# A change to a kernel

A Trainium2 kernel in Tile for eight cores. Each change is traced through the code before it is run; then its result is given, and at the end why.

## The inputs

From the reference program:

~~~python
kernel_name = 'mk_adaln_d1_jaxref_r8_1b26e7'
~~~

The reference program's inputs, by name, type and shape, before any split over the cores:

~~~text
L0_attn_x: bfloat16 [8, 1024, 128]
L0_attn_ln1_w: bfloat16 [6, 128]
L0_attn_ln1_b: bfloat16 [6, 128]
L0_attn_wq: bfloat16 [6, 128, 128]
L0_attn_wk: bfloat16 [6, 128, 128]
L0_attn_wv: bfloat16 [6, 128, 128]
L0_attn_wo: bfloat16 [6, 128, 128]
L0_attn_bo: bfloat16 [6, 128]
L0_attn_ln2_w: bfloat16 [6, 128]
L0_attn_ln2_b: bfloat16 [6, 128]
L0_attn_w1: bfloat16 [6, 128, 512]
L0_attn_w2: bfloat16 [6, 512, 128]
L0_ffn_w_gate: bfloat16 [352, 128]
L0_ffn_w_up: bfloat16 [352, 128]
L0_ffn_w_down: bfloat16 [128, 352]
L0_c: bfloat16 [8, 128]
L0_wmod: bfloat16 [128, 768]
~~~

## The kernel

This version passes the check below.

~~~python
from types import SimpleNamespace
import numpy as np
from concourse import mybir
F32 = mybir.dt.float32
F16 = mybir.dt.float16
BF16 = mybir.dt.bfloat16
I32 = mybir.dt.int32
F32R = mybir.dt.float32r
I16 = mybir.dt.int16
AF = mybir.ActivationFunctionType
OP = mybir.AluOpType
AX = mybir.AxisListType
ALL = ("core_a", "core_b", "hbm")
DEPTH = 6
LN_EPS = 1e-5
def input_shard_spec():
    return {"L0_attn_x": (ALL, None, None), "L0_c": (ALL, None)}
def _consts():
    ident = np.eye(128, dtype=np.float32)
    mask = np.kron(np.eye(8, dtype=np.float32), np.ones((16, 16), np.float32))
    c32 = np.concatenate([ident, mask], axis=1)
    cen = ident - np.float32(1.0 / 128.0)
    c16 = np.concatenate([ident, cen], axis=1).astype(np.float16)
    return c32, c16
def kernel(tc, ins, outs):
    nc = tc.nc
    V, S, G, T = nc.vector, nc.scalar, nc.gpsimd, nc.tensor
    ET = mybir.EngineType
    out = outs[0]
    x_in, c_in = ins["L0_attn_x"], ins["L0_c"]
    c32_np, c16_np = _consts()
    c32_d = nc.inline_tensor(c32_np, name="c32")
    c16_d = nc.inline_tensor(c16_np, name="c16")
    with (
        tc.sbuf_pool(name="const", bufs=1) as cp,
        tc.sbuf_pool(name="work", bufs=2) as wp,
        tc.sbuf_pool(name="wq", bufs=1) as wp1,
        tc.sbuf_pool(name="small", bufs=4) as sp,
        tc.psum_pool(name="res", bufs=1) as rp,
        tc.psum_pool(name="tp", bufs=2) as tpp,
        tc.psum_pool(name="gp", bufs=1) as gpp,
        tc.psum_pool(name="mm", bufs=3) as mp,
    ):
        def mm(out_, lhsT, rhs, start=True, stop=True):
            T.matmul(out_, lhsT, rhs, start=start, stop=stop, skip_group_check=True)
        c32 = cp.tile([128, 256], F32, name="c32s")
        c16 = cp.tile([128, 256], F16, name="c16s")
        x0 = cp.tile([128, 8, 128], BF16, name="x0")
        rows = cp.tile([30, 128], BF16, name="rows")
        wqkv = cp.tile([128, DEPTH, 3, 128], BF16, name="wqkv")
        wo_b = cp.tile([128, DEPTH, 128], BF16, name="wo_b")
        w1 = cp.tile([128, DEPTH, 512], BF16, name="w1")
        w2 = cp.tile([128, DEPTH, 4, 128], BF16, name="w2")
        wmod = cp.tile([128, 768], BF16, name="wmod")
        wf_b = cp.tile([128, 1120], BF16, name="wf_b")
        xv = x_in[0].rearrange("(p j) d -> p j d", p=128)
        crow = cp.tile([1, 128], BF16, name="crow")
        def lw(n, l0, l1):
            return ins["L0_attn_" + n][l0:l1].rearrange("l p d -> p l d")
        S.dma_start(out=crow[:], in_=c_in[:, :])
        S.dma_start(out=wmod[:, 0:256], in_=ins["L0_wmod"][:, 0:256])
        S.preload_act_table_set("natural_log_exp_and_others")
        S.dma_start(out=c16[:], in_=c16_d[:, :])
        S.dma_start(out=wmod[:, 256:768], in_=ins["L0_wmod"][:, 256:768])
        for i, n in enumerate(("ln1_w", "ln1_b", "ln2_w", "ln2_b", "bo")):
            G.dma_start(out=rows[6 * i:6 * i + 6, :], in_=ins["L0_attn_" + n][:, :])
        nc.sync.dma_start(out=x0[:, 0:4], in_=xv[:, 0:4])
        nc.sync.dma_start(out=x0[:, 4:8], in_=xv[:, 4:8])
        nc.sync.dma_start(out=c32[:], in_=c32_d[:, :])
        for i, n in ((1, "wk"), (0, "wq"), (2, "wv")):
            nc.sync.dma_start(out=wqkv[:, :, i], in_=lw(n, 0, 6))
        for l0, l1 in ((0, 1), (1, 6)):
            nc.sync.dma_start(out=w1[:, l0:l1], in_=lw("w1", l0, l1))
            nc.sync.dma_start(out=w2[:, l0:l1], in_=ins["L0_attn_w2"][l0:l1].rearrange("l (c p) d -> p l c d", p=128))
            if l0 == 0:
                nc.sync.dma_start(out=wo_b[:], in_=lw("wo", 0, 6))
        for i, n in enumerate(("w_gate", "w_up")):
            w = ins["L0_ffn_" + n]
            G.memset(wf_b[96:128, 384 * i + 256:384 * i + 384], 0.0)
            nc.sync.dma_start(out=wf_b[:, 384 * i:384 * i + 256].rearrange("p (c d) -> p c d", c=2),
                              in_=w[0:256, :].rearrange("(c p) d -> p c d", p=128))
            nc.sync.dma_start(out=wf_b[0:96, 384 * i + 256:384 * i + 384], in_=w[256:352, :])
        nc.sync.dma_start(out=wf_b[:, 768:1120], in_=ins["L0_ffn_w_down"][:, :])
        id32, mask = c32[:, 0:128], c32[:, 128:256]
        id16, cen = c16[:, 0:128], c16[:, 128:256]
        eps = cp.tile([128, 1], F32, name="eps")
        V.memset(eps[:], LN_EPS)
        ones_r = cp.tile([128, 128], F32, name="ones_r")
        V.memset(ones_r[:], 1.0)
        ones_b = cp.tile([128, 1], BF16, name="ones_b")
        V.memset(ones_b[:], 1.0)
        onesb2 = cp.tile([128, 128], BF16, name="onesb2")
        V.memset(onesb2[:], 1.0)
        rows16 = cp.tile([30, 128], F32, name="rows16")
        vec = cp.tile([128, 31], F32, name="vec")
        vecb = cp.tile([128, 31], BF16, name="vecb")
        idb = cp.tile([128, 128], BF16, name="idb")
        mask_r = cp.tile([128, 128], F32R, name="mask_r")
        cen_r = cp.tile([128, 128], F32R, name="cen_r")
        wo = cp.tile([128, DEPTH, 128], F32R, name="wo")
        w99 = cp.tile([128, DEPTH], F32, name="w99")
        bias = cp.tile([128, DEPTH, 6], F32, name="bias")
        wqk = cp.tile([128, DEPTH, 2, 128], F16, name="wqk")
        wv = cp.tile([128, DEPTH, 128], F32R, name="wv")
        w1f = cp.tile([128, DEPTH, 512], F16, name="w1f")
        w12 = cp.tile([128, DEPTH, 128], F16, name="w12")
        cc = cp.tile([128, DEPTH, 128], F32, name="cc")
        fb = cp.tile([128, DEPTH, 128], BF16, name="fb")
        def prep(l):
            t = {}
            def pool_a():
                t["sa"] = wp.tile([128, 384], F32R, name="sa")
                G.tensor_scalar(t["sa"][:], wqkv[:, l].rearrange("p a b -> p (a b)"), vec[:, 1 + l:2 + l], 1.0, OP.mult, OP.mult)
                t["bob"] = wp.tile([128, 128], BF16, name="bob")
                G.tensor_copy(t["bob"][:], vecb[:, 25 + l:26 + l].to_broadcast([128, 128]))
            def pool_b():
                t["s1"] = wp.tile([128, 512], F16, name="s1")
                G.tensor_scalar(t["s1"][:], w1[:, l], w99[:, l:l + 1], 1.0, OP.mult, OP.mult)
            def qkv_mm():
                t["pa"] = ps = mp.tile([128, 512], F32, tag="mm", name="pa")
                mm(ps[:, 0:384], cen_r[:], t["sa"][:])
                mm(ps[:, 384:385], wqkv[:, l, 0], vecb[:, 7 + l:8 + l])
                mm(ps[:, 385:386], wqkv[:, l, 2], vecb[:, 7 + l:8 + l])
                for c in range(4):
                    mm(ps[:, 386 + c:387 + c], w1[:, l, 128 * c:128 * c + 128], vecb[:, 19 + l:20 + l])
            def qk_ev():
                S.copy(wqk[:, l].rearrange("p a b -> p (a b)"), t["pa"][:, 0:256])
            def v_ev():
                ps = t["pa"]
                S.copy(bias[:, l], ps[:, 384:390])
                S.copy(wv[:, l], ps[:, 256:384])
                G.tensor_scalar(bias[:, l, 2:6], bias[:, l, 2:6], 0.99, 1.0, OP.mult, OP.mult)
                t["bv"] = wp.tile([128, 128], F32R, name="bv")
                G.tensor_copy(t["bv"][:], bias[:, l, 1:2].to_broadcast([128, 128]))
                t["cb"] = wp.tile([128, 4, 128], F16, name="cb")
                G.tensor_copy(t["cb"][:], bias[:, l, 2:6].unsqueeze(2).to_broadcast([128, 4, 128]))
            def w1_mm():
                t["pb"] = mp.tile([128, 512], F32, tag="mm", name="pb")
                mm(t["pb"][:], cen, t["s1"][:])
            def w1_ev():
                S.copy(w1f[:, l], t["pb"][:])
            def w1t_mm():
                t["pc"] = mp.tile([128, 1024], F16, tag="mm", name="pc")
                for c in range(4):
                    T.transpose(t["pc"][:, 128 * c:128 * c + 128], w1f[:, l, 128 * c:128 * c + 128], id16)
            def w1t_ev():
                t["w1T"] = wp.tile([128, 512], F16, name="w1T")
                S.copy(t["w1T"][:], t["pc"][:, 0:512])
            def w2_mm():
                t["pd"] = ps = gpp.tile([128, 512], F32, tag="g", name="pd")
                for c in range(4):
                    mm(ps[:, 0:128], t["w1T"][:, 128 * c:128 * c + 128], w2[:, l, c], c == 0, c == 3)
                for c in range(4):
                    mm(ps[:, 128:256], t["cb"][:, c], w2[:, l, c], c == 0, c == 3)
                mm(ps[:, 256:384], t["bv"][:], wo[:, l], True, False)
                mm(ps[:, 256:384], t["bob"][:], idb[:], False, True)
            def cc_ev():
                V.tensor_scalar(cc[:, l], t["pd"][:, 256:384], 0.125, None, OP.mult)
            def w12_ev():
                V.tensor_scalar(w12[:, l], t["pd"][:, 0:128], 0.01 / 0.99, None, OP.mult)
            def fb_ev():
                V.tensor_scalar(fb[:, l], t["pd"][:, 128:256], 0.01 / 0.99 / 128, None, OP.mult)
            def everything():
                for f in (pool_a, pool_b, qkv_mm, qk_ev, v_ev, w1_mm, w1_ev, w1t_mm, w1t_ev, w2_mm, cc_ev, w12_ev, fb_ev):
                    f()
            return SimpleNamespace(**{k: v for k, v in locals().items() if callable(v)})
        def moments(src, n):
            st = sp.tile([128, n, 6], F32, name="st")
            mv = sp.tile([128, n, 2], F32, name="mv")
            for j in range(n):
                V.bn_stats(st[:, j], src(j))
            for j in range(n):
                V.bn_aggr(mv[:, j], st[:, j])
            return mv
        def stats(src, n):
            mv = moments(src, n)
            return mv, rstd(mv, n)
        def rstd(mv, n):
            lnv = sp.tile([128, n], F32, name="lnv")
            S.activation(lnv[:], mv[:, :, 1], AF.Ln, bias=eps[:, 0:1])
            r = sp.tile([128, n], F32, name="r")
            S.activation(r[:], lnv[:], AF.Exp, scale=-0.5)
            return r
        def norm_act(dst, src, mv, r, n):
            nmr = sp.tile([128, n], F32, name="nmr")
            V.scalar_tensor_tensor(nmr[:], mv[:, :, 0], -1.0, r[:], OP.mult, OP.mult)
            for j in range(n):
                S.activation(dst(j), src(j), AF.Identity, bias=nmr[:, j:j + 1], scale=r[:, j:j + 1])
        res = [rp.tile([128, 4, 128], F32, name=f"res{h}") for h in range(2)]
        mod = cp.tile([128, 6, 128], F32, name="mod")
        sgb = cp.tile([128, 128], F16, name="sgb")
        hx = cp.tile([128, 8, 128], F32, name="hx")
        mv0, r0 = {}, {}
        def x0_stats(h):
            mv0[h] = moments(lambda j: x0[:, 4 * h + j], 4)
        def modulation():
            cps = mp.tile([128, 512], F32, tag="mm", name="cps")
            mm(cps[:, 0:1], crow[:], ones_b[0:1, :])
            V.tensor_copy(vec[:, 0:1], cps[:, 0:1])
            sg = cp.tile([128, 3], F32, name="sg")
            S.activation(sg[:, 0:1], vec[:, 0:1], AF.Exp, scale=-1.0)
            S.activation(sg[:, 1:2], sg[:, 0:1], AF.Ln, bias=1.0)
            S.activation(sg[:, 2:3], sg[:, 1:2], AF.Exp, scale=-1.0)
            return sg
        def modulation2(sg):
            V.tensor_scalar(sgb[:], ones_r[:], sg[:, 2:3], vec[:, 0:1], OP.mult, OP.mult)
            mps = mp.tile([128, 512], F32, tag="mm", name="mps")
            mm(mps[:, 0:128], sgb[:], wmod[:, 128:256])
            V.tensor_scalar(mod[:, 1], mps[:, 0:128], 1.0, None, OP.add)
            seed_sa()
        def seed_sa():
            for h in range(2):
                mm(res[h][:], sgb[:], wmod[:, 0:128].unsqueeze(1).to_broadcast([128, 4, 128]), True, True)
        def h_a(h):
            norm_act(lambda j: hx[:, 4 * h + j], lambda j: x0[:, 4 * h + j], mv0[h], r0[h], 4)
        def h_b(h):
            hb = hx[:, 4 * h:4 * h + 4]
            V.tensor_tensor(hb, hb, mod[:, 1].unsqueeze(1).to_broadcast([128, 4, 128]), OP.mult)
            V.tensor_tensor(res[h][:], res[h][:], hb, OP.add)
        def vectors():
            V.tensor_copy(rows16[:], rows[:])
            vps = gpp.tile([128, 512], F32, tag="g", name="vps")
            T.transpose(vps[:, 0:30], rows16[:], id32[0:30, 0:30])
            V.tensor_copy(vec[:, 1:31], vps[:, 0:30])
            V.tensor_copy(vecb[:, 1:31], vec[:, 1:31])
        def pool_consts():
            G.tensor_copy(cen_r[:], cen)
            G.tensor_copy(mask_r[:], mask)
            G.tensor_copy(idb[:], id16)
            G.tensor_scalar(w99[:], vec[:, 13:19], 0.99, 1.0, OP.mult, OP.mult)
        preps = [prep(l) for l in range(DEPTH)]
        def ln_T(nm):
            y = wp.tile([128, 8, 128], F16, name="y" + nm)
            yT = wp.tile([128, 8, 128], F16, name="yT" + nm)
            def half(h):
                for p in range(2):
                    a = 4 * h + 2 * p
                    src = res[h][:, 2 * p:2 * p + 2]
                    _, r = stats(lambda j: src[:, j], 2)
                    V.tensor_tensor(y[:, a:a + 2], src, r[:].unsqueeze(2).to_broadcast([128, 2, 128]), OP.mult)
                    tp = tpp.tile([128, 2, 128], F16, tag="tp", name="tp" + nm)
                    for j in range(2):
                        T.transpose(tp[:, j], y[:, a + j], id16)
                    V.tensor_copy(yT[:, a:a + 2], tp[:])
            return y, yT, half
        class LN:
            def __init__(self, nm):
                self.nm = nm
                self.y = [wp.tile([128, 4, 128], F16, name=f"y{nm}{h}") for h in range(2)]
                self.yT = [wp.tile([128, 4, 128], F16, name=f"yT{nm}{h}") for h in range(2)]
                self.r, self.tp, self.mv = {}, {}, {}
            def src(self, p):
                return res[p // 2][:, 2 * (p % 2):2 * (p % 2) + 2]
            def st(self, p, rs=True):
                self.mv[p] = moments(lambda j: self.src(p)[:, j], 2)
                if rs:
                    self.rs(p)
            def rs(self, p):
                self.r[p] = rstd(self.mv[p], 2)
            def tt(self, p):
                y = self.y[p // 2][:, 2 * (p % 2):2 * (p % 2) + 2]
                V.tensor_tensor(y, self.src(p), self.r[p][:].unsqueeze(2).to_broadcast([128, 2, 128]), OP.mult)
                tp = tpp.tile([128, 2, 128], F16, tag="tp", name="tp" + self.nm)
                for j in range(2):
                    T.transpose(tp[:, j], y[:, j], id16)
                self.tp[p] = tp
            def ev(self, p, act):
                (S.copy if act else V.tensor_copy)(self.yT[p // 2][:, 2 * (p % 2):2 * (p % 2) + 2], self.tp[p][:])
        def warm(n):
            t = mp.tile([128, 512], F32, tag="mm", name="warm")
            for _ in range(n):
                mm(t[:], id16, w1f[:, 0])
        def ln1_start(N):
            N.st(0)
            N.st(1)
        def ln1_mid(N):
            N.tt(0)
            N.tt(1)
            N.ev(0, True)
            N.ev(1, True)
        def attn(l, N, fill):
            ek = [wp.tile([128, 4, 128], BF16, name=f"ek{h}") for h in range(2)]
            qp, eq, sps, lns, lne, qs = {}, {}, {}, {}, {}, {}
            def k_mm(h):
                kp = mp.tile([128, 4, 128], F32, tag="mm", name="kp")
                for j in range(4):
                    mm(kp[:, j], N.yT[h][:, j], wqk[:, l, 1])
                S.activation(ek[h][:], kp[:], AF.Exp)
            def q_mm(h):
                qp[h] = mp.tile([128, 4, 128], F32, tag="mm", name="qps")
                mm(qp[h][:], wqk[:, l, 0], N.yT[h][:])
            def q_exp(h):
                eq[h] = wp.tile([128, 4, 128], F32R, name="eq")
                S.activation(eq[h][:], qp[h][:], AF.Exp, bias=bias[:, l, 0:1])
            def q_sum(h):
                sps[h] = tpp.tile([128, 512], F32, tag="tp", name="sps")
                mm(sps[h][:], mask_r[:], eq[h][:])
            def q_inv(h):
                lns[h] = wp.tile([128, 512], F32, name="lns")
                S.activation(lns[h][:], sps[h][:], AF.Ln)
                lne[h] = wp.tile([128, 4, 128], F32, name="lne")
                S.activation(lne[h][:].rearrange("p a b -> p (a b)"), lns[h][:], AF.Exp, scale=-1.0)
            def q_fin(h):
                qs[h] = wp.tile([128, 4, 128], F16, name="qs")
                V.tensor_tensor(qs[h][:], eq[h][:], lne[h][:], OP.mult)
            gt = None
            def alloc_g():
                nonlocal gt
                gt = gpp.tile([128, 512], F32, tag="g", name="gt")
            def g_mm(h):
                for j in range(4):
                    mm(gt[:, 0:128], N.y[h][:, j], ek[h][:, j], h + j == 0, h + j == 4)
                for j in range(4):
                    mm(gt[:, 128:129], ek[h][:, j], ones_b[:], False, h + j == 4)
            k_mm(0)
            q_mm(0)
            q_exp(0)
            fill("e0")
            N.ev(2, False)
            fill("e1")
            N.ev(3, False)
            fill("e2")
            k_mm(1)
            fill("k")
            q_mm(1)
            q_exp(1)
            q_sum(0)
            q_inv(0)
            alloc_g()
            g_mm(0)
            g_mm(1)
            gts = wp.tile([128, 128], F32R, name="gts")
            V.tensor_copy(gts[:], gt[:, 0:128])
            rs = sp.tile([128, 1], F32, name="rsk")
            V.reciprocal(rs[:], gt[:, 128:129])
            q_sum(1)
            q_inv(1)
            mm(gt[:, 256:384], wv[:, l], gts[:])
            cxs = wp.tile([128, 128], F32R, name="cxs")
            V.tensor_tensor(cxs[:], gt[:, 256:384], mask, OP.mult)
            mm(gt[:, 384:512], cxs[:], wo[:, l])
            fill("g0")
            q_fin(0)
            M = wp.tile([128, 128], F16, name="M")
            V.scalar_tensor_tensor(M[:], gt[:, 384:512], rs[:, 0:1], cc[:, l], OP.mult, OP.add)
            fill("g1")
            q_fin(1)
            for h in range(2):
                for j in range(4):
                    mm(res[h][:, j], qs[h][:, j], M[:], False, True)
            fill("g")
        def ffn(l, fill, last):
            L = LN("f")
            hp, hd = {}, {}
            def h_mm(h, c):
                hp[h, c] = gpp.tile([128, 512], F32, tag="g", name="hpg") if c == 3 else mp.tile([128, 512], F32, tag="mm", name="hp")
                mm(hp[h, c][:], w1f[:, l, 128 * c:128 * c + 128], L.yT[h][:])
            def relu(h, c, act):
                hd[h, c] = wp.tile([128, 512], F16, name="hd", bufs=4)
                b = bias[:, l, 2 + c:3 + c]
                if act:
                    S.activation(hd[h, c][:], hp[h, c][:], AF.Relu, bias=b)
                else:
                    V.tensor_scalar(hd[h, c][:], hp[h, c][:], b, 0.0, OP.add, OP.max)
            def o_mm(h, c):
                for j in range(4):
                    mm(res[h][:, j], hd[h, c][:, 128 * j:128 * j + 128], w2[:, l, c], False, True)
            def const_mm(h):
                mm(res[h][:], onesb2[:], fb[:, l].unsqueeze(1).to_broadcast([128, 4, 128]), False, True)
            def lin_mm(h):
                for j in range(4):
                    mm(res[h][:, j], L.yT[h][:, j], w12[:, l], False, True)
            L.st(0)
            L.st(1)
            L.st(2)
            warm(2)
            L.tt(0)
            L.tt(1)
            const_mm(0)
            fill("p0")
            L.ev(0, True)
            L.ev(1, True)
            L.st(3)
            L.tt(2)
            h_mm(0, 0)
            relu(0, 0, True)
            h_mm(0, 1)
            L.ev(2, False)
            L.tt(3)
            h_mm(0, 2)
            relu(0, 1, False)
            relu(0, 2, True)
            L.ev(3, False)
            lin_mm(0)
            h_mm(0, 3)
            o_mm(0, 0)
            relu(0, 3, False)
            o_mm(0, 1)
            const_mm(1)
            h_mm(1, 0)
            relu(1, 0, True)
            o_mm(0, 2)
            h_mm(1, 1)
            relu(1, 1, False)
            h_mm(1, 2)
            relu(1, 2, True)
            o_mm(0, 3)
            lin_mm(1)
            N = None if last else LN("a")
            h_mm(1, 3)
            relu(1, 3, True)
            if not last:
                N.st(0)
            o_mm(1, 0)
            if not last:
                N.st(1)
            o_mm(1, 1)
            o_mm(1, 2)
            o_mm(1, 3)
            if not last:
                fill("w")
                N.st(2)
                N.st(3)
                fill("w2")
                warm(3)
                N.tt(0)
                N.tt(1)
                N.ev(0, True)
                N.ev(1, True)
                N.tt(2)
                N.tt(3)
            return N
        def quant(dst, src, nb, bview, am_view, pool, nm, xe, re, dts):
            dt, sdt = dts
            it, em, cm = (I32, 0x7F800000, 1.5 * 2 ** 22) if dt is F32 else (I16, 0x7C00, 768.0)
            am = wp.tile([128, nb], F32, name="am" + nm)
            V.tensor_reduce(am[:], am_view, AX.X, OP.max, apply_absolute_value=True)
            yield
            rs = wp.tile([128, nb], F32, name="rs" + nm)
            V.tensor_scalar(rs[:], am[:], (1.0 + 2.0 ** -21) / 6.0, 1e-12, OP.mult, OP.max)
            yield
            V.reciprocal(rs[:], rs[:])
            sc = wp.tile([128, nb], sdt, name="sc" + nm)
            V.tensor_scalar(sc[:], am[:], 1.0 / 6.0, 1e-12, OP.mult, OP.max)
            yield
            xn = pool.tile([128, nb * 16], dt, name="xn" + nm)
            ct = pool.tile([128, nb * 16], dt, name="ct" + nm)
            xe[0].tensor_tensor(bview(xn, False), src, bview(rs, True), OP.mult)
            yield
            V.tensor_scalar(ct[:].bitcast(it), xn[:].bitcast(it), em, None, OP.bitwise_and)
            yield
            V.tensor_scalar(ct[:], ct[:], 1.0, cm, OP.max, OP.mult)
            yield
            re.tensor_tensor(xn[:], xn[:], ct[:], OP.add)
            yield
            re.tensor_tensor(xn[:], xn[:], ct[:], OP.subtract)
            yield
            xe[1].tensor_tensor(dst, bview(xn, False), bview(sc, True), OP.mult)
            yield
        wguT = cp.tile([128, 2, 352], F16, name="wguT")
        wdT = cp.tile([128, 3, 128], F16, name="wdT")
        wq16 = cp.tile([128, 6, 128], F16, name="wq16")
        wd16 = cp.tile([128, 352], F16, name="wd16")
        def kb(a):
            return lambda t, b: (t[:].rearrange("p (a b) -> p a b", a=a).unsqueeze(2).to_broadcast([128, a, 16, t.shape[1] // a])
                                 if b else t[:].rearrange("p (a k b) -> p a k b", a=a, k=16))
        def quant_gu(i):
            src = wf_b[:, 384 * i:384 * i + 384]
            return quant(wq16[:, 3 * i:3 * i + 3].rearrange("p a (k b) -> p a k b", k=16),
                  src.rearrange("p (a b k) -> p a k b", a=3, k=16), 24, kb(3),
                  src.rearrange("p (b k) -> p b k", k=16), wp1, "w", (G, G), G, (F32, F32))
        def quant_d():
            src = wf_b[:, 768:1120]
            return quant(wd16[:].rearrange("p (a k b) -> p a k b", a=1, k=16), src.rearrange("p (a b k) -> p a k b", a=1, k=16),
                  22, kb(1), src.rearrange("p (b k) -> p b k", k=16), wp1, "d", (G, G), G, (F32, F32))
        def quant_T():
            for i in range(2):
                tp = mp.tile([128, 1024], F16, tag="mm", name="tpw")
                for c in range(3):
                    n = 128 if c < 2 else 96
                    T.transpose(tp[:, 128 * c:128 * c + n], wq16[0:n, 3 * i + c, :], id16[0:n, 0:n])
                V.tensor_copy(wguT[:, i].rearrange("p (k b) -> p b k", k=16), tp[:, 0:352].rearrange("p (b k) -> p b k", k=16))
            tp = mp.tile([128, 1024], F16, tag="mm", name="tpw")
            for c in range(3):
                n = 128 if c < 2 else 96
                T.transpose(tp[0:n, 128 * c:128 * c + 128], wd16[:, 128 * c:128 * c + n], id16)
            V.tensor_copy(wdT[:, 0:2].rearrange("p a b -> p (a b)"), tp[:, 0:256])
            V.tensor_copy(wdT[0:96, 2, :], tp[0:96, 256:384])
        def rest_of_mod():
            for i in (2, 3, 4, 5):
                mps_ = mp.tile([128, 512], F32, tag="mm", name="mps2")
                mm(mps_[:, 0:128], sgb[:], wmod[:, 128 * i:128 * i + 128])
                V.tensor_scalar(mod[:, i], mps_[:, 0:128], 1.0 if i == 4 else 0.0, None, OP.add)
            for k, i in enumerate((2, 5)):
                sgn = wp.tile([128, 128], F32, name="sgn")
                mag = wp.tile([128, 128], F32, name="mag")
                V.tensor_scalar(sgn[:], mod[:, i], 0.0, 2.0, OP.is_ge, OP.mult)
                V.scalar_tensor_tensor(mag[:], mod[:, i], -1.0, mod[:, i], OP.mult, OP.max)
                V.tensor_scalar(mag[:], mag[:], 0.25, None, OP.max)
                V.scalar_tensor_tensor(gates[:, k], sgn[:], -1.0, mag[:], OP.add, OP.mult)
        gates = cp.tile([128, 2, 128], F32, name="gates")
        q0, q1, q2 = quant_gu(0), quant_gu(1), quant_d()
        def take(g, n=None):
            def go():
                for _ in g if n is None else range(n):
                    if n is not None:
                        next(g)
            return go
        q0, q1, q2 = quant_gu(0), quant_gu(1), quant_d()
        def first_prep():
            preps[1].w1_mm()
            preps[1].w1_ev()
            preps[2].pool_b()
        extra = {(0, "g"): [rest_of_mod], (0, "k"): [preps[0].w2_mm, preps[0].cc_ev, preps[0].w12_ev, preps[0].fb_ev, first_prep], (1, "k"): [take(q0, 4)], (2, "k"): [take(q0), take(q1, 4)],
                 (3, "k"): [take(q1), take(q2, 4)], (4, "k"): [take(q2)], (5, "k"): [quant_T]}
        def inter(*gens):
            gens = list(gens)
            while gens:
                for g in list(gens):
                    if next(g, g) is g:
                        gens.remove(g)
        outs_sb = [cp.tile([128, 2, 128], BF16, name=f"outs_sb{q}") for q in range(4)]
        every = [cp.tile([128, 8, 256], BF16, name=f"every{q}") for q in range(4)]
        x1 = [cp.tile([128, 2, 128], F32, name=f"x1_{q}") for q in range(4)]
        hh = [cp.tile([128, 2, 128], F32, name=f"hh{q}") for q in range(4)]
        h2q = [cp.tile([128, 2, 352], BF16, name=f"h2q{q}") for q in range(4)]
        def bc2(t):
            return t.unsqueeze(1).to_broadcast([128, 2, 128])
        def q_view(t, b):
            return (t[:].rearrange("p (a b) -> p a b", a=2).unsqueeze(2).to_broadcast([128, 2, 16, t.shape[1] // 2])
                    if b else t[:].rearrange("p (a k b) -> p a k b", a=2, k=16))
        mvs, rds = {}, {}
        def x1_q(q):
            src = res[q // 2][:, 2 * (q % 2):2 * (q % 2) + 2]
            V.tensor_tensor(x1[q][:], src, bc2(gates[:, 0]), OP.mult)
        def x0_q(q):
            V.tensor_tensor(x1[q][:], x1[q][:], x0[:, 2 * q:2 * q + 2], OP.add)
        def mom_q(q):
            mvs[q] = moments(lambda j: x1[q][:, j], 2)
            rds[q] = rstd(mvs[q], 2)
        def norm_dve(q):
            for j in range(2):
                V.scalar_tensor_tensor(hh[q][:, j], x1[q][:, j], mvs[q][:, j, 0:1], mod[:, 4], OP.subtract, OP.mult)
                yield
            for j in range(2):
                V.scalar_tensor_tensor(hh[q][:, j], hh[q][:, j], rds[q][:, j:j + 1], mod[:, 3], OP.mult, OP.add)
                yield
        def norm_a(q):
            norm_act(lambda j: hh[q][:, j], lambda j: x1[q][:, j], mvs[q], rds[q], 2)
        def norm_b(q):
            V.tensor_tensor(hh[q][:], hh[q][:], bc2(mod[:, 4]), OP.mult)
            G.tensor_tensor(hh[q][:], hh[q][:], bc2(mod[:, 3]), OP.add)
        def up_q(q, xe):
            hq = wp.tile([128, 2, 128], F16, name="hq")
            yield from quant(hq[:].rearrange("p a (k b) -> p a k b", k=16), hh[q][:].rearrange("p a (b k) -> p a k b", k=16),
                             16, q_view, hh[q][:].rearrange("p a (b k) -> p (a b) k", k=16), wp, "h", xe, V, (F32, F16))
            tp = tpp.tile([128, 1024], F16, tag="tp", name="tph")
            for j in range(2):
                T.transpose(tp[:, 128 * j:128 * j + 128], hq[:, j], id16)
            hqT = wp.tile([128, 256], F16, name="hqT")
            S.copy(hqT[:], tp[:, 0:256])
            h2 = wp.tile([128, 2, 352], F32, name=f"h2_{q % 2}")
            gu[q] = h2
            for j in range(2):
                gp = mp.tile([128, 512], F32, tag="mm", name="gp")
                mm(gp[:, 0:352], hqT[:, 128 * j:128 * j + 128], wguT[:, 0])
                sl = wp.tile([128, 352], F32, name=f"sl{q % 2}{j}")
                S.activation(sl[:], gp[:, 0:352], AF.Silu)
                up = mp.tile([128, 512], F32, tag="mm", name="up")
                mm(up[:, 0:352], hqT[:, 128 * j:128 * j + 128], wguT[:, 1])
                us = wp.tile([128, 352], F32, name=f"us{q % 2}{j}")
                S.copy(us[:], up[:, 0:352])
                G.tensor_tensor(h2[:, j], sl[:], us[:], OP.mult)
            yield
        gu = {}
        def h2_q(q, xe):
            h2 = gu[q]
            yield from quant(h2q[q][:].rearrange("p a (k b) -> p a k b", k=16), h2[:].rearrange("p a (k b) -> p a k b", k=16),
                             44, q_view, h2[:].rearrange("p a (k b) -> p a b k", k=16), wp, "g", xe, V, (F16, BF16))
        ops = {}
        def down_q(q):
            h2T = wp.tile([128, 3, 256], BF16, name="h2T")
            for c in range(3):
                n = 128 if c < 2 else 96
                tp = tpp.tile([128, 1024], BF16, tag="tp", name="tpg")
                for j in range(2):
                    T.transpose(tp[0:n, 128 * j:128 * j + 128], h2q[q][:, j, 128 * c:128 * c + n], idb[:])
                (V.tensor_copy if c == 1 and q == 3 else S.copy)(h2T[0:n, c], tp[0:n, 0:256])
            ops[q] = op = mp.tile([128, 2, 128], F32, tag="mm", name="op")
            for j in range(2):
                for c in range(3):
                    n = 128 if c < 2 else 96
                    mm(op[:, j], h2T[0:n, c, 128 * j:128 * j + 128], wdT[0:n, c], c == 0, c == 2)
        def out_q(q, cc_):
            t2 = wp.tile([128, 2, 128], F32, name="t2")
            V.tensor_tensor(t2[:], ops[q][:], bc2(gates[:, 1]), OP.mult)
            V.tensor_tensor(outs_sb[q][:], t2[:], x1[q][:], OP.add)
            cc_.remote_dma_broadcast_einops(every[q][:], outs_sb[q][:].rearrange("p a b -> p (a b)"), remote_sem=cc_.sems[q],
                                            repeat="R p f -> S p R f")
        def store_q(q, cc_):
            cc_.wait_inc(cc_.sems[q], 16, acquire=[every[q][:]])
            nc.sync.dma_start(out=out[:, :, :].rearrange("r (p j) d -> p r j d", p=128)[:, :, 2 * q:2 * q + 2],
                              in_=every[q][:].rearrange("p r (j d) -> p r j d", j=2))
        with tc.manual_schedule(engines={ET.PE, ET.Activation, ET.DVE, ET.Pool}):
            x0_stats(0)
            sg_ = modulation()
            r0[0] = rstd(mv0[0], 4)
            x0_stats(1)
            r0[1] = rstd(mv0[1], 4)
            h_a(0)
            h_a(1)
            modulation2(sg_)
            vectors()
            pool_consts()
            preps[0].pool_a()
            preps[0].pool_b()
            G.tensor_copy(wo[:], wo_b[:])
            preps[1].pool_a()
            preps[1].pool_b()
            N = LN("a")
            h_b(0)
            N.st(0)
            N.st(1)
            h_b(1)
            preps[0].qkv_mm()
            preps[0].qk_ev()
            preps[0].v_ev()
            N.tt(0)
            N.tt(1)
            N.st(2)
            N.st(3)
            N.ev(0, True)
            N.ev(1, True)
            preps[0].w1_mm()
            preps[0].w1_ev()
            N.tt(2)
            N.tt(3)
            preps[0].w1t_mm()
            preps[0].w1t_ev()
            for l in range(DEPTH):
                ready = preps[l]
                cur = preps[l + 1] if l + 1 < DEPTH else None
                far = preps[l + 2] if l + 2 < DEPTH else None
                def fill(point):
                    if cur:
                        if point == "g0":
                            cur.qkv_mm()
                        elif point == "g1":
                            cur.v_ev()
                            cur.qk_ev()
                        elif point == "g":
                            cur.w1t_mm()
                        elif point == "p0":
                            cur.w1t_ev()
                            if far:
                                far.pool_a()
                            if l + 3 < DEPTH:
                                preps[l + 3].pool_b()
                        elif point == "w2":
                            cur.w2_mm()
                    if far and point == "w":
                        far.w1_mm()
                        far.w1_ev()
                    if l:
                        if point == "e0":
                            ready.cc_ev()
                        elif point == "e1":
                            ready.w12_ev()
                        elif point == "e2":
                            ready.fb_ev()
                    for f in extra.get((l, point), ()):
                        f()
                attn(l, N, fill)
                N = ffn(l, fill, l + 1 == DEPTH)
            def seq(*gens):
                for g in gens:
                    yield from g
            def once(f, *args):
                f(*args)
                yield
            for f, q in ((x1_q, 0), (x1_q, 1), (x0_q, 0), (x0_q, 1), (mom_q, 0), (mom_q, 1), (x1_q, 2), (x1_q, 3)):
                f(q)
            inter(norm_dve(0), norm_dve(1))
            for f, q in ((x0_q, 2), (x0_q, 3), (mom_q, 2), (mom_q, 3)):
                f(q)
            S.preload_act_table_set("silu_and_others")
            norm_a(2)
            norm_a(3)
            g0, g1 = up_q(0, (V, V)), up_q(1, (V, V))
            for _ in range(6):
                next(g0), next(g1)
            norm_b(2)
            norm_b(3)
            inter(g0, g1)
            inter(up_q(2, (V, V)), up_q(3, (V, V)))
            with tc.collective(replica_groups=[list(range(8))], shared_outs=[e[:] for e in every], sems=4) as cx:
                inter(h2_q(0, (V, V)), h2_q(1, (V, V)))
                down_q(0)
                down_q(1)
                b, c = h2_q(2, (V, V)), h2_q(3, (V, V))
                order = (b, b, lambda: out_q(0, cx), b, b, c, b, lambda: out_q(1, cx), b, c, b, c, b, c, b)
                for g in order:
                    g() if callable(g) else next(g)
                down_q(2)
                inter(c)
                down_q(3)
                out_q(2, cx)
                out_q(3, cx)
                for q in range(4):
                    store_q(q, cx)
~~~

## The check

Each version is built for the chip and then run in the instruction-level simulator with its race detector on. The run must end, and the outputs must be finite and agree with the reference within bounds. A version can fail by a data race, a semaphore race, a deadlock, NaN or inf, wrong values, a read of memory that it has not written, or a refusal by the build. The simulator fills memory that was never written with NaN and refuses most reads of bytes that still belong to an earlier tile. Tile gives a tile its slot at its first write; tiles of one tag take their slots in the order in which the code first writes them, while other ready work may be reordered; a deadlock over slots is found when the kernel is built.

## Change 1, to the kernel above

~~~diff
--- before.py
+++ after.py
@@ -13,6 +13,7 @@
 ALL = ("core_a", "core_b", "hbm")
 DEPTH = 6
 LN_EPS = 1e-5
+LIMIT = 66.0
 def input_shard_spec():
     return {"L0_attn_x": (ALL, None, None), "L0_c": (ALL, None)}
 def _consts():
@@ -229,20 +230,6 @@
             G.tensor_copy(idb[:], id16)
             G.tensor_scalar(w99[:], vec[:, 13:19], 0.99, 1.0, OP.mult, OP.mult)
         preps = [prep(l) for l in range(DEPTH)]
-        def ln_T(nm):
-            y = wp.tile([128, 8, 128], F16, name="y" + nm)
-            yT = wp.tile([128, 8, 128], F16, name="yT" + nm)
-            def half(h):
-                for p in range(2):
-                    a = 4 * h + 2 * p
-                    src = res[h][:, 2 * p:2 * p + 2]
-                    _, r = stats(lambda j: src[:, j], 2)
-                    V.tensor_tensor(y[:, a:a + 2], src, r[:].unsqueeze(2).to_broadcast([128, 2, 128]), OP.mult)
-                    tp = tpp.tile([128, 2, 128], F16, tag="tp", name="tp" + nm)
-                    for j in range(2):
-                        T.transpose(tp[:, j], y[:, a + j], id16)
-                    V.tensor_copy(yT[:, a:a + 2], tp[:])
-            return y, yT, half
         class LN:
             def __init__(self, nm):
                 self.nm = nm
@@ -270,14 +257,6 @@
             t = mp.tile([128, 512], F32, tag="mm", name="warm")
             for _ in range(n):
                 mm(t[:], id16, w1f[:, 0])
-        def ln1_start(N):
-            N.st(0)
-            N.st(1)
-        def ln1_mid(N):
-            N.tt(0)
-            N.tt(1)
-            N.ev(0, True)
-            N.ev(1, True)
         def attn(l, N, fill):
             ek = [wp.tile([128, 4, 128], BF16, name=f"ek{h}") for h in range(2)]
             qp, eq, sps, lns, lne, qs = {}, {}, {}, {}, {}, {}
@@ -430,6 +409,97 @@
                 N.tt(2)
                 N.tt(3)
             return N
+        sq = wp1.tile([128, DEPTH, 2, 128], BF16, name="sq")
+        bound = cp.tile([128, 3 * DEPTH + 1], F32, name="bound")
+        flag = cp.tile([1, 1], I32, name="flag")
+        def bound_sq():
+            G.tensor_tensor(sq[:], wqk[:], wqk[:], OP.mult)
+        def bound_mm():
+            bp = mp.tile([128, 512], F32, tag="mm", name="bp")
+            for l in range(DEPTH):
+                for i in range(2):
+                    mm(bp[:, 2 * l + i:2 * l + i + 1], sq[:, l, i], ones_b[:])
+            S.activation(bound[:, 0:12], bp[:, 0:12], AF.Ln, scale=128.0)
+            S.activation(bound[:, 0:12], bound[:, 0:12], AF.Exp, scale=0.5)
+            S.activation(bound[:, 12:18], bias[:, :, 0], AF.Abs)
+            bq = bound[:, 0:12].rearrange("p (l i) -> p l i", i=2)[:, :, 0]
+            G.tensor_tensor(bq, bq, bound[:, 12:18], OP.add)
+        def bound_max():
+            V.tensor_reduce(bound[:, 18:19], bound[:, 0:12], AX.X, OP.max)
+            bt = mp.tile([128, 512], F32, tag="mm", name="bt")
+            T.transpose(bt[0:1, 0:128], bound[:, 18:19], id32)
+            V.tensor_reduce(bound[0:1, 12:13], bt[0:1, 0:128], AX.X, OP.max)
+            V.tensor_scalar(flag[:], bound[0:1, 12:13], LIMIT, None, OP.is_lt)
+        def true_max_layers():
+            seed_sa()
+            for h in range(2):
+                V.tensor_tensor(res[h][:], res[h][:], hx[:, 4 * h:4 * h + 4], OP.add)
+            for l in range(DEPTH):
+                true_max_attn(l)
+                ffn(l, lambda point: None, True)
+        def true_max_attn(l):
+            N = LN("a")
+            for p in range(4):
+                N.st(p)
+                N.tt(p)
+                N.ev(p, True)
+            ek = [wp.tile([128, 4, 128], BF16, name=f"ek{h}") for h in range(2)]
+            km = sp.tile([128, 4], F32, name="km")
+            kT = []
+            for h in range(2):
+                kT.append(mp.tile([128, 512], F32, tag="mm", name="kT"))
+                mm(kT[h][:], wqk[:, l, 1], N.yT[h][:])
+                V.tensor_reduce(km[:, h:h + 1], kT[h][:], AX.X, OP.max)
+            V.tensor_tensor(km[:, 2:3], km[:, 0:1], km[:, 1:2], OP.max)
+            V.tensor_scalar(km[:, 3:4], km[:, 2:3], -1.0, None, OP.mult)
+            for h in range(2):
+                eT = wp.tile([128, 4, 128], BF16, tag="yTf0", name="eT")
+                S.activation(eT[:].rearrange("p a b -> p (a b)"), kT[h][:], AF.Exp, bias=km[:, 3:4])
+                tp = tpp.tile([128, 4, 128], BF16, tag="tp", name="tpk")
+                for j in range(4):
+                    T.transpose(tp[:, j], eT[:, j], idb[:])
+                V.tensor_copy(ek[h][:], tp[:])
+            gt = gpp.tile([128, 512], F32, tag="g", name="gt")
+            for h in range(2):
+                for j in range(4):
+                    mm(gt[:, 0:128], N.y[h][:, j], ek[h][:, j], h + j == 0, h + j == 4)
+                for j in range(4):
+                    mm(gt[:, 128:129], ek[h][:, j], ones_b[:], False, h + j == 4)
+            gts = wp.tile([128, 128], F32R, name="gts")
+            V.tensor_copy(gts[:], gt[:, 0:128])
+            rs = sp.tile([128, 1], F32, name="rsk")
+            V.reciprocal(rs[:], gt[:, 128:129])
+            mm(gt[:, 256:384], wv[:, l], gts[:])
+            cxs = wp.tile([128, 128], F32R, name="cxs")
+            V.tensor_tensor(cxs[:], gt[:, 256:384], mask, OP.mult)
+            mm(gt[:, 384:512], cxs[:], wo[:, l])
+            M = wp.tile([128, 128], F16, name="M")
+            V.scalar_tensor_tensor(M[:], gt[:, 384:512], rs[:, 0:1], cc[:, l], OP.mult, OP.add)
+            bd = wp.tile([128, 128], F32, tag="bv", name="bd")
+            V.tensor_scalar(bd[:], id32, bias[:, l, 0:1], None, OP.mult)
+            for h in range(2):
+                qt = mp.tile([128, 4, 128], F32, tag="mm", name="qt")
+                for j in range(4):
+                    mm(qt[:, j], N.yT[h][:, j], wqk[:, l, 0], True, False)
+                    mm(qt[:, j], ones_r[:], bd[:], False, True)
+                qm = wp.tile([128, 32], F32, name="qm")
+                e = wp.tile([128, 32, 16], F32, tag="lns", name="qe")
+                qv = qt[:].rearrange("p a (b k) -> p (a b) k", k=16)
+                V.tensor_reduce(qm[:], qv, AX.X, OP.max)
+                V.tensor_tensor(e[:], qv, qm[:].unsqueeze(2).to_broadcast([128, 32, 16]), OP.subtract)
+                S.activation(e[:], e[:], AF.Exp)
+                V.tensor_reduce(qm[:], e[:], AX.X, OP.add)
+                V.reciprocal(qm[:], qm[:])
+                qn = wp.tile([128, 4, 128], F16, tag="qs", name="qn")
+                V.tensor_tensor(qn[:].rearrange("p a (b k) -> p (a b) k", k=16), e[:],
+                                qm[:].unsqueeze(2).to_broadcast([128, 32, 16]), OP.mult)
+                tp = tpp.tile([128, 4, 128], F16, tag="tp", name="tpq")
+                for j in range(4):
+                    T.transpose(tp[:, j], qn[:, j], id16)
+                qs = wp.tile([128, 4, 128], F16, name="qs")
+                V.tensor_copy(qs[:], tp[:])
+                for j in range(4):
+                    mm(res[h][:, j], qs[:, j], M[:], False, True)
         def quant(dst, src, nb, bview, am_view, pool, nm, xe, re, dts):
             dt, sdt = dts
             it, em, cm = (I32, 0x7F800000, 1.5 * 2 ** 22) if dt is F32 else (I16, 0x7C00, 768.0)
@@ -499,7 +569,6 @@
                 V.tensor_scalar(mag[:], mag[:], 0.25, None, OP.max)
                 V.scalar_tensor_tensor(gates[:, k], sgn[:], -1.0, mag[:], OP.add, OP.mult)
         gates = cp.tile([128, 2, 128], F32, name="gates")
-        q0, q1, q2 = quant_gu(0), quant_gu(1), quant_d()
         def take(g, n=None):
             def go():
                 for _ in g if n is None else range(n):
@@ -511,8 +580,12 @@
             preps[1].w1_mm()
             preps[1].w1_ev()
             preps[2].pool_b()
+        def load_flag():
+            nonlocal safe
+            safe = nc.values_load(flag[:], engines=[ET.PE, ET.Activation, ET.DVE, ET.Pool], min_val=0, max_val=1)
+        safe = None
         extra = {(0, "g"): [rest_of_mod], (0, "k"): [preps[0].w2_mm, preps[0].cc_ev, preps[0].w12_ev, preps[0].fb_ev, first_prep], (1, "k"): [take(q0, 4)], (2, "k"): [take(q0), take(q1, 4)],
-                 (3, "k"): [take(q1), take(q2, 4)], (4, "k"): [take(q2)], (5, "k"): [quant_T]}
+                 (3, "k"): [take(q1), take(q2, 4)], (4, "k"): [take(q2)], (5, "k"): [quant_T], (5, "e0"): [bound_sq], (5, "g"): [bound_mm], (5, "p0"): [bound_max, load_flag]}
         def inter(*gens):
             gens = list(gens)
             while gens:
@@ -564,11 +637,11 @@
             for j in range(2):
                 gp = mp.tile([128, 512], F32, tag="mm", name="gp")
                 mm(gp[:, 0:352], hqT[:, 128 * j:128 * j + 128], wguT[:, 0])
-                sl = wp.tile([128, 352], F32, name=f"sl{q % 2}{j}")
+                sl = wp.tile([128, 352], F32, name=f"sl{q % 2}{j}", bufs=1)
                 S.activation(sl[:], gp[:, 0:352], AF.Silu)
                 up = mp.tile([128, 512], F32, tag="mm", name="up")
                 mm(up[:, 0:352], hqT[:, 128 * j:128 * j + 128], wguT[:, 1])
-                us = wp.tile([128, 352], F32, name=f"us{q % 2}{j}")
+                us = wp.tile([128, 352], F32, name=f"us{q % 2}{j}", bufs=1)
                 S.copy(us[:], up[:, 0:352])
                 G.tensor_tensor(h2[:, j], sl[:], us[:], OP.mult)
             yield
@@ -672,12 +745,8 @@
                         f()
                 attn(l, N, fill)
                 N = ffn(l, fill, l + 1 == DEPTH)
-            def seq(*gens):
-                for g in gens:
-                    yield from g
-            def once(f, *args):
-                f(*args)
-                yield
+            with tc.If(safe == 0):
+                true_max_layers()
             for f, q in ((x1_q, 0), (x1_q, 1), (x0_q, 0), (x0_q, 1), (mom_q, 0), (mom_q, 1), (x1_q, 2), (x1_q, 3)):
                 f(q)
             inter(norm_dve(0), norm_dve(1))
~~~

### Trace

1. The diff in order.
- `LIMIT = 66.0` is a constant.
- `ln_T`, `ln1_start` and `ln1_mid` go.
- `sq` (pool `wq`, 6·2·128·2 = 3072 B), `bound` [128,19] F32 and `flag` [1,1] I32 appear.
- `bound_sq`, `bound_mm` and `bound_max` use Pool, PE, ACT and DVE, plus two tiles of tag `mm`.
- `true_max_layers` and `true_max_attn` form a fallback on `res`, `hx` and the tags `mm`, `tp`, `g`, `yTf0`, `bv`, `lns`, `qs`; new tags are `km` and `qm`.
- One duplicate `q0, q1, q2` line goes.
- `load_flag` and three `extra` keys for layer 5 are added.
- `sl`/`us` get `bufs=1`.
- `seq` and `once` go; `with tc.If(safe == 0)` comes after the layer loop.

2. Removed names. `ln_T`, `ln1_start`, `ln1_mid`, `seq` and `once` have no caller in the printed code; the tail loops are written `for f, q in (...)`. The duplicate generators were never advanced, and the second assignment remains ahead of `extra`. No instruction or wait leaves with them.

3. Space. `sq` adds 3072 B, `bound` and `flag` 80 B, `qm` 2·128 B, `km` 4·16 B. Eight tags `sl{0,1}{0,1}` and `us{0,1}{0,1}` lose one slot of 352·4 = 1408 B each, so 11264 B go. The net is a saving. The reused tags fit: `e` is 32·16·4 = 2048 B against `lns` 512·4; `bd` is 512 B against `bv` 512; `eT` and `qn` are 1024 B, as `yTf0` and `qs` are. PSUM keeps 2+2+1+3 = 8 banks; `tpk` and `tpq` take 1024 B each, inside a bank.

4. Can `bufs=1` lock? The tile `sl00` of q=0 is read by `G.tensor_tensor(h2[:, j], sl[:], us[:], OP.mult)`. The next `sl00` is written by q=2, in `inter(up_q(2, ...), up_q(3, ...))`, after `inter(g0, g1)` has emitted that Pool read. The Pool read needs only earlier ACT writes, so ACT waits for it and continues. It costs overlap only.

5. `bound_sq` at (5,"e0"). Is all of `wqk` written? Layers 1 to 5 come from `cur.qk_ev()` at "g1" of layers 0 to 4, layer 0 from `preps[0].qk_ev()` before the loop. Layer 5's is emitted in layer 4, so the read at layer 5 is complete. Pool reads and writes SBUF only, and both inputs start at partition 0.

6. `bound_mm` at (5,"g"). Twelve products write columns 2l+i, 0 to 11, of `bp`, each with start. As the Trainium skill states for PSUM, a first matmul clears written-bits over its bank and leaves the data, so earlier columns survive. The stationary operand `sq[:, l, i]` is 128×128 BF16 and the moving one `ones_b` is [128,1] BF16; output partition = weight column. ACT then forms Exp(0.5·Ln(128·s)), the square root. `bias[:, :, 0]` is [128,6]; v_ev wrote all six layers by layer 4. Column 0 is the q bias, on the same output-dim partitions, so the strided add `bq` pairs with it. `Abs` is one of the cheap functions that the skill says every table set carries. Ln of zero would need a zero weight column; nothing printed produces one.

7. `bound_max` at (5,"p0"). Reduction over 0:12 writes column 18. The transpose takes [128,1] to `bt[0:1,0:128]` with `id32`, all fp32. The DVE maximum goes to `bound[0:1,12:13]`, whose earlier reader on Pool is a tracked dependency. `flag` gets 1 or 0 as I32. All 19 columns are written before use. `mm` slots: `warm`, then `bp` before it, `bt` after; `bp` is read by ACT before `warm`'s successors matter, so the ring of 3 turns.

8. `load_flag`. Does a register load stall the engine that must produce the flag? PE's transpose and DVE's compare are emitted before the load on their queues, ACT's square root and Pool's add at "g". Each engine's load waits on work that lies behind it. No cycle. `safe` is bound in `kernel`, so `nonlocal` resolves, and point "p0" of layer 5 runs before `tc.If`. The four engines loaded cover the body: seed_sa, attention and ffn emit PE, ACT and DVE only. How the builder handles the If inside `manual_schedule` and the sync engine is not printed.

9. The fallback, if taken. `seed_sa` restarts `res[0]` and `res[1]` with start=True, which sets every bit. `h_b` had multiplied `hx` in place by `mod[:, 1]`, so `res += hx` rebuilds the first state; `sgb`, `wmod` and `hx` have no later writer. Later matmuls use start False and accumulate on set bits.

10. Keys. `kT[h]` is [d, 512 tokens]; two `mm` slots stay live while no third is needed. The maximum over tokens per d goes to `km[:, 2]`, its negative to `km[:, 3]`, a per-partition ACT bias. `eT` transposes through `idb`, BF16 to BF16, into `ek` [tokens, d]. The factor exp(-max) cancels because numerator and sum both use `ek`. In `gt` the first matmul clears the bank, so column 128 overwrites first and then adds, as in `attn`.

11. Queries. For each j the pair `True, False` then `False, True` completes before the next start, so clearing bits at j+1 loses nothing. Σ ones_r·bd adds bias[c] to every token row. Softmax runs over groups of 16: 4·8 = 32 rows, matching `qm` [128,32] and the mask blocks. `qn` and `qs` share two slots: h=0 takes both; h=1's `qn` waits for the transposes, its `qs` for the `res` matmuls, each emitted before. `tpq` holds one of two `tp` slots and is evacuated at once. Every DVE operation has at most one PSUM tensor input.

12. ffn inside the If. `ffn(l, lambda point: None, True)` allocates `LN("f")`; its `yTf0` comes after both `eT` tiles, whose transposes have been emitted. With `last` true nothing survives the layer. `w1f`, `w12`, `fb`, `cc`, `wv`, `w2` and `wo` are constants with all six layers written: layer 5's cc_ev, w12_ev and fb_ev are emitted at e0 to e2 of layer 5, before the If.

13. After the If, `x1_q` reads `res`, correct on either path. The table in use stays natural-log-exp inside the body (Ln, Exp, Relu, copy), so `mom_q` finds its functions; silu is preloaded later.

14. Weighing. No data or slot fault was found, and both paths give the same layer result, so the outcome does not hang on which side of 66 the bound falls. The riskiest new access is the four-engine load of `flag`; it is closed by `V.tensor_scalar(flag[:], ...)` emitted ahead of `load_flag` in the same list. The residual doubt is the builder's treatment of `tc.If` under a manual schedule. The forecast is a pass.

Verdict before the run: it passes the check (chance of passing: 79 in 100).

### Result

The version passed the check.

## Why change 1 passed

A near version deadlocked:

~~~text
concourse.bass_interp.DeadlockException: Deadlock detected!
Tile bt_2255 (needed by I-2256, InstMatmult from kernel.py::430) is waiting for a slot of tag 'tp' of pool 'tp' (bufs=2); all of that tag's slots are held by tpf_2246, tpf_2250.
If the tiles on a line above must be live at the same time, raise bufs= for their tag or give some of them another tag.
Core 0, ins I-2257, InstTensorReduce from kernel.py::431 deadlocked waiting for instruction I-2256, InstMatmult from kernel.py::430 to complete in instruction I-2257
Core 0, ins I-2258, InstTensorScalarPtr from kernel.py::432 deadlocked waiting for instruction I-2257, InstTensorReduce from kernel.py::431 to complete in instruction I-2258
[cut]
~~~

From that version to this one:

~~~diff
--- before.py
+++ after.py
@@ -427,5 +427,5 @@
         def bound_max():
             V.tensor_reduce(bound[:, 18:19], bound[:, 0:12], AX.X, OP.max)
-            bt = tpp.tile([128, 512], F32, tag="tp", name="bt")
+            bt = mp.tile([128, 512], F32, tag="mm", name="bt")
             T.transpose(bt[0:1, 0:128], bound[:, 18:19], id32)
             V.tensor_reduce(bound[0:1, 12:13], bt[0:1, 0:128], AX.X, OP.max)
~~~

The easiest place to break was the PSUM slot of `bt` at point "p0" of layer 5. `ffn` runs `L.tt(0)` and `L.tt(1)`, which take both slots of tag `tp`, then `fill("p0")`, and only afterwards `L.ev(0, True)` and `L.ev(1, True)`, the ACT copies that free them. `load_flag` stands in the same "p0" list, so ACT's load of `flag` is ahead of those copies.

The near version put `bt` in tag `tp`. Its message says that `bt_2255` waits for a slot "held by tpf_2246, tpf_2250", and that the reduction I-2257 and compare I-2258 wait behind the transpose. The rest is cut. The closing link is likely ACT's load: it needs `flag`, which needs `bt`, while the copies freeing `tp` lie behind that load. Tile found this in the build, so no program came of it.

Here `bt = mp.tile([128, 512], F32, tag="mm", name="bt")` avoids the cycle. Up to "p0" of layer 5 the last `mm` tiles in order are the second `qps`, `bp`, `warm`, `bt`. With 3 slots, `bp` and `warm` hold at most two, and the `mm` tiles before them, `qps` the last, have their readers emitted before "p0": `q_exp(1)` was emitted earlier on ACT. The message shows the deciding rule at work: a tile must wait while every slot of its tag is held. That the ACT copies are what would release the `tp` slots is read from the code.

On a chip. No chip run of this version is shown, and a pass in the simulator leaves that open.

The trace in hindsight. The forecast was right. Step 8 came nearest: it asked whether a load could stall the producer of `flag` and named its compute inputs, but not the slot `bt` needs or the two ACT copies queued behind ACT's load. Step 7 called the `mm` ring of 3 sound without naming the earlier tile; recounted, the last one before `bp` and `warm` is the second `qps`, read by `q_exp(1)` before "p0". Step 8 left the builder's handling of `tc.If` under a manual schedule unprinted; the pass settles that the build accepts it. Whether the run entered the fallback is not shown, so the values argued in steps 9 to 12 rest on the code alone; its slots were at least accepted by the build.

To carry over. When a value load that holds an engine is put into a fill point, list the tiles live there per tag, and check that no tile feeding the load needs a slot whose freeing copy is queued behind that load on the same engine.
